# A change to a kernel

A Trainium2 kernel in raw Bass. Each change is traced through the code before it is run; then its result is given, and at the end why.

## The inputs

From the reference program:

~~~python
kernel_name = 'mk_xattn_seq_d1_seqx_r2_51e4e8'
~~~

The reference program's inputs, by name, type and shape:

~~~text
x: float32 [4, 2048, 640]
ctx_768: float32 [4, 154, 384]
L0_xattn_Wq: float32 [640, 640]
L0_xattn_Wk: float32 [384, 640]
L0_xattn_Wv: float32 [384, 640]
L0_xattn_Wq_ca: float32 [4, 640]
L0_xattn_Wk_ca: float32 [384, 640]
L0_xattn_Wv_ca: float32 [384, 640]
L0_xattn_Wout: float32 [640, 640]
L0_xattn_b_out: float32 [640]
~~~

## The kernel

This version passes the check below. Parts that the changes do not touch are left out, as marked.

~~~python
from contextlib import ExitStack
import numpy as np
import concourse.bass as bass
from concourse import mybir
F32 = mybir.dt.float32
F32R = mybir.dt.float32r
ACT = mybir.ActivationFunctionType
ALU = mybir.AluOpType
AX_X = mybir.AxisListType.X
B, S, HID = 4, 2048, 640
HEADS, DH = 8, 80
CAD, TOK, CTX = 384, 4, 154
KEYS = CTX - TOK
SCALE = float(DH) ** -0.5
P = 128
KT = HID // P
CT = CAD // P
CHUNK = 512
CHUNKS = S // CHUNK
ST = CHUNK // P
NST = S // P
VW = DH + 1
REM = KEYS - P
GRP = 4
KR = 120
# ... lines 26 to 29 left out
V_SHARED = [n for n in range(VT_HALF) if len(V_HEADS[n]) == 2]
ENC_W = max(KR * n % KEYS for n in range(VT_HALF)) + KR
HT = HEADS * TOK
# ... lines 33 to 36 left out
WIN = max(int(ROW_OF[CHUNK * i + CHUNK - 1]) - WIN0[i] + 1 for i in range(CHUNKS))
TILE_HEADS = [[h for h in range(HEADS) if h * DH < (j + 1) * P and (h + 1) * DH > j * P] for j in range(KT)]
PAIRS = [(j, h) for j in range(KT) for h in TILE_HEADS[j]]
PAIR_AT = {jh: n for n, jh in enumerate(PAIRS)}
BANK_HEADS = [[0, 1, 2], [3, 4, 5], [6, 7]]
def score_runs():
    runs = []
    for bank, heads in enumerate(BANK_HEADS):
        for j in range(KT):
            own = [h for h in TILE_HEADS[j] if h in heads]
            if own:
                runs.append((bank, j, own[0], len(own)))
    return runs
RUNS = score_runs()
SLOTS = S // P
def turns():
    order = []
    for s in range(SLOTS):
        c, t = divmod(s, ST)
# ... lines 56 to 64 stand in the diff
        order += [("o", s, 0), ("o", s, 1)]
    used, copied, use, bank = [0, 0], [0, 0], {}, 1
    for name in order:
        bank = name[2] if name[0] == "o" else 1 - bank
        use[name] = (bank, used[bank], copied[bank])
        used[bank] += 1
        copied[bank] += name[0] != "o"
# ... lines 72 to 81 left out
GX = CHUNKS * KT
# ... lines 83 to 85 left out
XT_STORES = [sum(m % XT_RING == n for m in range(KT, GX)) for n in range(XT_RING)]
XT_NTH = [sum(k % XT_RING == m % XT_RING for k in range(KT, m + 1)) for m in range(GX)]
Q0_MM = 3 * KT
RUNG = 16
DIFF = TOK - 1
YW = HEADS * DIFF
GYW = YW + TOK
SW = GYW + 1
PHASES, GROUPS = 2, 4
UNITS = CHUNKS * CT * GROUPS
# ... lines 96 to 114 stand in the diff
        order.append(("x", m))
        if m > KT and m % KT == 2:
            order.append(("g", m // KT - 1))
    return order + [("g", CHUNKS - 1)]
PIECES = turned_pieces()
E_W = GROUPS * CAD
def constants():
    ident = np.eye(P, dtype=np.float32)
    head_of = np.zeros((P, KT, HEADS), np.float32)
# ... lines 124 to 130 left out
    rem_of = np.zeros((KR, len(V_SHARED), 2), np.float32)
# ... lines 132 to 139 left out
class Steps:
    def __init__(self, eng, sem, rounds, per_round):
        self.eng, self.sem, self.base, self.per_round, self.n = eng, sem, rounds * per_round, per_round, 0
    def done(self, instruction):
        instruction.then_inc(self.sem, 1)
        self.n += 1
        self.eng.wait_ge(self.sem, self.base + self.n)
    def close(self):
        assert self.n == self.per_round, (self.n, self.per_round)
def cross_attention(nc, x, ctx, Wq, Wk, Wv, Wq_ca, Wk_ca, Wv_ca, Wout, b_out,
                    c_ident, c_head_of, c_block_of, c_pick, c_rem_of, c_last_row, c_hi_lo, c_spread, out):
    with ExitStack() as stack:
        def sb(name, shape, dt=F32):
            return stack.enter_context(nc.sbuf_tensor(name, shape, dt))
        def sem(name):
            return stack.enter_context(nc.semaphore(name))
# ... lines 156 to 160 left out
        wo_h, wo_l = sb("wo_h", [P, KT, HID], F32R), sb("wo_l", [P, KT, HID], F32R)
        vw2_b = sb("vw2_b", [3 * HT + 2, HID], F32R)
        vw2_all = nc.dram_tensor("vw2_all", (3, B * HT, HID), F32, kind="Internal").ap()
        gyw_b = sb("gyw_b", [P, len(PAIRS), GYW])
        gyw_all = nc.dram_tensor("gyw_all", (B, P, len(PAIRS) * GYW), F32, kind="Internal").ap()
        xc = sb("xc", [P, 2 * ST, HID])
        xt_h, xt_l = sb("xt_h", [P, KT, CHUNK], F32R), sb("xt_l", [P, KT, CHUNK], F32R)
        xt_raw = xt_l[:, :, :].bitcast(F32)
        xt_all = nc.dram_tensor("xt_all", (B * CHUNKS, P, KT * CHUNK), F32, kind="Internal").ap()
        y_all = sb("y_all", [P, NST, HEADS, SW + 3])
        y_flat = y_all[:, :, :, :].rearrange("p s h n -> p (s h n)")
        wk = y_flat[:, 0:CT * HID].rearrange("p (k n) -> p k n", k=CT)
        wv = y_flat[:, CT * HID:2 * CT * HID].rearrange("p (k n) -> p k n", k=CT)
        ca_rows4 = sb("ca_rows4", [TOK, CAD])
        ctx_in = sb("ctx_in", [P, 2, CAD])
        ca_hl = sb("ca_hl", [P, 2, CT, TOK])
# ... lines 177 to 183 stand in the diff
        z_norm = sb("z_norm", [WIN, CHUNKS * GROUPS, YW])
        s2_diff = sb("s2_diff", [WIN, 2, CHUNKS, YW])
        s2 = sb("s2", [WIN, CHUNKS, HT])
        s2_max = sb("s2_max", [WIN, CHUNKS * HEADS])
        p2 = sb("p2", [WIN, CHUNKS, HT])
        p2_rep = sb("p2_rep", [WIN, CHUNKS, 3, HT])
        p2_chunk = sb("p2_chunk", [WIN, 3 * HT])
        pick = sb("pick", [WIN, CHUNK])
        p2_rows = sb("p2_rows", [3 * HT + 2, 2, CHUNK], F32R)
        keys_h, keys_l = sb("keys_h", [P, len(PAIRS), KEYS], F32R), sb("keys_l", [P, len(PAIRS), KEYS], F32R)
        v_all = sb("v_all", [KR, 2, VT_HALF, 2, VW])
        qt_h, qt_l = sb("qt_h", [P, KT, CHUNK], F32R), sb("qt_l", [P, KT, CHUNK], F32R)
        neg_max = sb("neg_max", [P, 2, HEADS])
        o_rec = sb("o_rec", [P, HEADS])
        ot = sb("ot", [P, 2, 2, HID], F32R)
# ... lines 199 to 209 left out
        probs = work[:, at:at + HEADS * KEYS]
# ... lines 211 to 231 left out
        ps_t = stack.enter_context(nc.psum_tensor("ps_t", [P, 2, 512], F32))
        ps_s = stack.enter_context(nc.psum_tensor("ps_s", [P, 3, 512], F32))
        ps_w = stack.enter_context(nc.psum_tensor("ps_w", [P, 3, 512], F32))
# ... lines 235 to 257 left out
        max_full, max_free, cst_max, ca_full, ca_ready = (
            sem("max_full"), sem("max_free"), sem("cst_max"), sem("ca_full"), sem("ca_ready"))
# ... lines 260 to 263 left out
        s2_ready, e2_ready, p2_ready = sem("s2_ready"), sem("e2_ready"), sem("p2_ready")
        pick_in, p2c_ready = sem("pick_in"), sem("p2c_ready")
        vw2_out, vw2_in, t_high = sem("vw2_out"), sem("vw2_in"), sem("t_high")
        t_full, t_free = [sem("t_full0"), sem("t_full1")], [sem("t_free0"), sem("t_free1")]
        s_full, nmax_ready, p_ready = sem("s_full"), sem("nmax_ready"), sem("p_ready")
        ov_full, on_ready, ot_high, ot_low, y_full, ya_ready, y_ready = (
            sem("ov_full"), sem("on_ready"), sem("ot_high"), sem("ot_low"), sem("y_full"),
# ... lines 271 to 277 left out
        def bank_of(use):
            return T_USE[use][0]
        def filled(b, use):
            return b * T_USED[T_USE[use][0]] + T_USE[use][1] + 1
# ... lines 282 to 285 left out
        piece_bank = {piece: ps_t[:, n % 2, :] for n, piece in enumerate(PIECES)}
# ... lines 287 to 289 left out
        z_banks = [ps_s[0:WIN, 0, :], ps_w[0:WIN, 0, :]]
        def gy(bank):
            return ps_w[:, bank, 0:2 * HEADS * GYW].rearrange("p (t h n) -> p t h n", t=2, h=HEADS)
        def v_psum(n):
            wide = 2 * len(V_HEADS[n]) * DH
            bank = {1: ps_w[:, 0, :], 2: ps_w[:, 1, :], 3: ps_s[:, 2, :]}.get(n, ps_t[:, 1, :])
# ... lines 296 to 305 stand in the diff
            sp.dma_start(stage_w, Wq.rearrange("(k p) n -> p k n", p=P)).then_inc(su_wq_in, 16)
            sp.dma_start(wk, Wk_ca.rearrange("(k p) n -> p k n", p=P)).then_inc(su_in, 16)
            sp.dma_start(wv, Wv_ca.rearrange("(k p) n -> p k n", p=P)).then_inc(su_in, 16)
            sp.wait_ge(kv2_ready, 1)
            sp.dma_start(stage_w, Wout.rearrange("(k p) n -> p k n", p=P)).then_inc(su_wout_in, 16)
            sp.wait_ge(gyw_out, 16)
            for b in range(B):
# ... lines 313 to 318 left out
                sp.dma_start(ctx_in[0:REM, 1, :],
                             ctx[bass.ds(b, 1), P:KEYS, :].rearrange("a p n -> p (a n)")).then_inc(kv_in, 16)
                sp.dma_start(ca_rows4[:, :],
                             ctx[bass.ds(b, 1), KEYS:CTX, :].rearrange("a p n -> p (a n)")).then_inc(kv_in, 16)
# ... lines 323 to 325 left out
                sp.wait_ge(y_ready, START + b * NST)
# ... lines 327 to 329 left out
                for i in range(CHUNKS):
                    if i:
                        for kt in range(KT):
                            m = i * KT + kt
                            sp.wait_ge(xt_copied, b * GX + m + 1)
                            sp.dma_start(xt_all[bass.ds(b * CHUNKS + i, 1), :, kt * CHUNK:(kt + 1) * CHUNK].rearrange(
                                "a p n -> p (a n)"), xt[:, m % XT_RING, :]).then_inc(xt_stored[m % XT_RING], 16)
                    sp.wait_ge(gx_turned, b * GX + (i + 1) * KT)
# ... lines 338 to 341 left out
                def load_pick(c):
                    use = ("gather", c - 1)
                    sp.wait_ge(t_full[bank_of(use)], filled(b, use))
# ... lines 345 to 349 left out
                for c in range(1, CHUNKS):
# ... lines 351 to 356 left out
                    else:
                        use = ("q", c - 1, KT - 1)
                        sp.wait_ge(t_full[bank_of(use)], filled(b, use))
                    load_xt(c)
                    if c > 1:
                        sp.wait_ge(y_ready, START + b * SLOTS + (c - 1) * ST)
# ... lines 363 to 366 left out
        def _(pe):
# ... lines 368 to 417 left out
            for b in range(B):
                pe.wait_ge(kv_in, 16 * KV_LOADS * (b + 1))
                pe.wait_ge(y_ready, START + b * NST)
# ... lines 421 to 437 left out
                for n in V_ORDER:
                    if n == 1:
                        pe.wait_ge(ca_base_ready, PHASES * (b + 1))
# ... lines 441 to 445 left out
                def products(i, kt):
                    pe.wait_ge(xt_copied, b * GX + i * KT + kt + 1)
# ... lines 448 to 457 left out
                def piece_free(piece):
                    n = PIECES.index(piece)
                    if n >= 2:
                        kind, old = PIECES[n - 2]
                        if kind == "x":
                            pe.wait_ge(xt_copied, b * GX + old + 1)
                        else:
                            pe.wait_ge(g_ready, b * CHUNKS + old + 1)
                def turn_g(i):
                    pe.wait_ge(g_split, b * CHUNKS + i + 1)
                    piece_free(("g", i))
                    for t in range(ST):
                        last = turned(piece_bank[("g", i)][:, t * P:(t + 1) * P], gst[:, t, :, :].rearrange("p h k -> p (h k)"))
                    last.then_inc(gt_full, 1)
                def max_unit(u):
                    phase, q, ct, r, bank = unit(u)
                    if u >= M_BANKS:
                        pe.wait_ge(max_free, b * PHASES * UNITS + u - M_BANKS + 1)
                    else:
# ... lines 477 to 483 stand in the diff
                       True).then_inc(max_full, 1)
                def max_units(first, n):
                    for u in range(first, first + n):
                        max_unit(u)
                def queries0(n, count):
                    for n in range(n, min(n + count, KT * Q0_MM)):
                        j, r = divmod(n, Q0_MM)
                        kt, part = divmod(r, 3)
                        if r == 0 and j == 3:
                            pe.wait_ge(y_copied, 2 * CHUNKS * (b + 1))
                        elif r == 0 and j:
                            pe.wait_ge(q0_free, b * KT + min(j, 3))
                        if j == 0 and part == 0:
                            pe.wait_ge(xt_ready, b * CHUNKS * KT + kt + 1)
                        cols = slice(j * P, (j + 1) * P)
                        last = mm(q0_banks[j], (wq_h, wq_h, wq_l)[part][:, kt, cols], (xt_h, xt_l, xt_h)[part][:, kt, :],
# ... lines 500 to 506 stand in the diff
                        if kt == 0:
                            pe.wait_ge(xc_in[i % 2], 16 * (b * XC_LOADS + i // 2 + 1))
                        if m == 1:
# ... lines 510 to 532 stand in the diff
                        last = turned(ps_s[:, T_BANK, c * P:(c + 1) * P], cst[:, c, a, :])
                    last.then_inc(ca_full, 1)
                def scores(a, st):
                    if st == 0:
                        pe.wait_ge(ca_ready, b * PHASES + a + 1)
                        if a == 0:
                            pe.wait_ge(q0_free, b * KT + 4)
                            pe.wait_ge(g_ready, CHUNKS * (b + 1))
                    for p in range(2):
                        k = (a * NST + st) * 2 + p
                        if k >= 2:
                            pe.wait_ge(w_ready, b * PHASES * NST * 2 + k - 1)
                        for r in (2 * p, 2 * p + 1):
                            rows = slice(32 * r, 32 * r + 32)
                            last = mm(score_banks[p][:, r % 2, :], g[rows, st * P:(st + 1) * P], ca_mat[rows, a, :], True, True)
                        last.then_inc(sc_full, 1)
                def weigh(a, st):
                    n = a * NST + st
                    pe.wait_ge(w_ready, b * PHASES * NST * 2 + n * 2 + 2)
# ... lines 552 to 554 left out
                    if st == 0 and a:
                        pe.wait_ge(ssum_ready, b * PHASES + a)
# ... lines 557 to 560 left out
                def turn_z(a):
                    pe.wait_ge(ssum_ready, b * PHASES + a + 1)
                    if a == 0:
                        pe.wait_ge(p_ready, b * SLOTS + 1)
                    if a:
                        pe.wait_ge(w_ready, (b + 1) * PHASES * NST * 2)
# ... lines 567 to 569 left out
                tile0, chunk0 = b * SLOTS, b * CHUNKS
                def queries(c):
                    pe.wait_ge(ot_low, tile0 + c * ST - 1)
                    for j in range(KT):
                        use = ("q", c, j)
                        if j == 0:
                            pe.wait_ge(t_free[bank_of(use)], before(b, use))
                            pe.wait_ge(t_free[1 - bank_of(use)], before(b, ("q", c, 1)))
                        elif j > 1:
                            pe.wait_ge(t_free[bank_of(use)], before(b, use))
# ... lines 580 to 585 left out
                        last.then_inc(t_full[bank_of(use)], 1)
                def gather(c):
                    use = ("gather", c)
                    pe.wait_ge(pick_in, 16 * (chunk0 + c + 1))
                    pe.wait_ge(p2c_ready, chunk0 + c + 1)
                    pe.wait_ge(t_free[bank_of(use)], before(b, use))
                    mm(ps_t[0:3 * HT, bank_of(use), :], p2_chunk[:, :], pick[:, :], True, True).then_inc(t_full[bank_of(use)], 1)
                def tile_scores(s, banks=(0, 1, 2)):
                    c, t = divmod(s, ST)
                    if s and banks[0] == 0:
                        pe.wait_ge(p_ready, tile0 + s)
                    if s == 1 and banks[0] == 0:
                        pe.wait_ge(z_done, PHASES * b + 1)
                    seen = None
                    for bank, j, h0, hs in RUNS:
                        if bank not in banks:
                            continue
                        if s == 0 and bank < 2:
                            pe.wait_ge(max_free, b * PHASES * UNITS + PHASES * UNITS - 2 + bank)
                        elif s == 0:
                            pe.wait_ge(ca_ready, (b + 1) * PHASES)
                        elif t == 0:
                            pe.wait_ge(t_free[bank_of(("q", c, j))], copied(b, ("q", c, j)))
                        c0 = (h0 - BANK_HEADS[bank][0]) * KEYS
                        at = PAIR_AT[(j, h0)]
                        rows = slice(t * P, (t + 1) * P)
                        last = mm3(ps_s[:, bank, c0:c0 + hs * KEYS], qt_h[:, j, rows], qt_l[:, j, rows],
                                   keys_h[:, at:at + hs, :].rearrange("p h k -> p (h k)"),
                                   keys_l[:, at:at + hs, :].rearrange("p h k -> p (h k)"), bank != seen, True)
                        seen = bank
                    if banks[-1] == 2:
                        last.then_inc(s_full, 1)
                def turn_weights(s, parts):
                    if parts[0] == 0:
                        if s:
                            pe.wait_ge(ot_low, tile0 + s)
                        pe.wait_ge(p_ready, tile0 + s + 1)
                    for part in parts:
                        use = ("p", s, part)
                        bank = bank_of(use)
                        pe.wait_ge(t_free[bank], before(b, use))
# ... lines 627 to 629 left out
                        last.then_inc(t_full[bank], 1)
                def values(s):
                    banks = (2, 0)
                    for n in range(VT):
                        r, m = divmod(n, VT_HALF)
                        if n % GRP == 0:
                            use = ("p", s, n // GRP)
                            pe.wait_ge(t_free[bank_of(use)], copied(b, use))
                        if n == VT_HALF:
                            pe.wait_ge(ya_ready, START + tile0 + s)
                            if s == 0:
                                pe.wait_ge(z_done, PHASES * (b + 1))
# ... lines 642 to 646 left out
                def turn_o(s):
                    pe.wait_ge(on_ready, tile0 + s + 1)
                    for bank in range(2):
                        pe.wait_ge(t_free[bank], before(b, ("o", s, bank)))
                    for j in range(KT):
                        last = turned(ps_t_flat[:, j * P:(j + 1) * P], o_norm[:, j * P:(j + 1) * P])
                        if j in (3, 4):
                            last.then_inc(t_full[j - 3], 1)
                def project(s, half, kts=range(KT)):
                    c, t = divmod(s, ST)
                    if kts[0]:
                        pass
                    elif half == 0:
                        pe.wait_ge(ot_low, tile0 + s + 1)
                        if t == 0:
                            pe.wait_ge(t_free[bank_of(("gather", c))], copied(b, ("gather", c)))
                    else:
                        pe.wait_ge(y_ready, START + tile0 + s)
                    cols = slice(half * HALF, (half + 1) * HALF)
                    for kt in kts:
                        rows = slice(kt * P, (kt + 1) * P)
                        mm3(ps_w[:, half, 0:HALF], ot_h[:, s % 2, rows], ot_l[:, s % 2, rows], wo_h[:, kt, cols],
                            wo_l[:, kt, cols], kt == 0, False)
# ... lines 670 to 694 stand in the diff
                tile_scores(1, (1, 2))
                pe.wait_ge(vw2_in, 16 * 3 * (b + 1))
                for s in range(SLOTS):
                    c, t = divmod(s, ST)
                    if s and s + 1 < SLOTS:
# ... lines 700 to 711 stand in the diff
                    if s:
                        project(s - 1, 1, range(0, 2))
                    turn_o(s)
                    if s:
                        project(s - 1, 1, range(2, KT))
                project(SLOTS - 1, 0)
                project(SLOTS - 1, 1)
        @block.scalar
        def _(act):
            copy, exp = ACT.Copy, ACT.Exp
# ... lines 722 to 729 left out
            for b in range(B):
                act.dma_start(o_tile[b * TOK:(b + 1) * TOK, 1, 0:CAD], ctx[b, KEYS:CTX, :]).then_inc(su_in, 16)
# ... lines 732 to 736 left out
            for b in range(B):
                act.wait_ge(enc_full, b + 1)
                enc_psum = ps_t[:, 0, 0:CT * KEYS].rearrange("p (c k) -> p c k", c=CT)
                nc.scalar.activation(enc_t[:, :, 0:KEYS], enc_psum, copy).then_inc(enc_ready, 1)
                nc.scalar.activation(enc_t[:, :, KEYS:ENC_W], enc_psum[:, :, 0:ENC_W - KEYS], copy).then_inc(enc_ready, 1)
                for a in range(PHASES):
                    act.wait_ge(ca_base_full, b * PHASES + a + 1)
                    nc.scalar.activation(ca_mat[:, a, :], ps_w[:, a, 0:CAD], copy).then_inc(ca_base_ready, 1)
                for m, n in enumerate(V_ORDER):
                    act.wait_ge(v_full, VT_HALF * b + max(m + 1, 2))
                    for i in range(len(V_HEADS[n])):
                        last = nc.scalar.activation(v_all[:, :, n, i, 0:DH], v_psum(n)[:, :, i * DH:(i + 1) * DH], copy,
                                                    scale=rem_of[:, V_SHARED.index(n), i:i + 1] if n in V_SHARED else 1.0)
                    last.then_inc(vals_ready, 1)
                def copy_x(m):
                    i, kt = divmod(m, KT)
                    act.wait_ge(gx_turned, b * GX + m + 1)
                    slot = m % XT_RING
                    if m >= XT_RING:
                        old = m - XT_RING
                        act.wait_ge(gx_used, b * GX + old + 1)
# ... lines 758 to 762 left out
                def copy_y(i):
                    act.wait_ge(gx_used, b * GX + (i + 1) * KT)
                    for bank in range(2):
                        st = i * ST + 2 * bank
                        nc.scalar.activation(y_all[:, st:st + 2, :, 0:GYW], gy(bank), copy).then_inc(y_copied, 1)
# ... lines 768 to 773 left out
                for k in range(2):
                    act.wait_ge(stored[k], START + 16 * b * (SLOTS // 2))
                if b == 0:
                    act.wait_ge(vw2_out, 16 * 3)
                for m in range(GX):
                    i, kt = divmod(m, KT)
                    copy_x(m)
                    if 1 <= m <= KT:
                        act.wait_ge(xt_copied, b * GX + m)
# ... lines 783 to 797 left out
                tile0 = b * SLOTS
                def high(dst, use):
                    act.wait_ge(t_full[bank_of(use)], filled(b, use))
                    nc.scalar.activation(dst, ps_t[:, bank_of(use), :], copy).then_inc(t_high, 1)
                def x_high(c, kt):
                    act.wait_ge(xt_in, 16 * (b * (CHUNKS - 1) + c))
                    nc.scalar.activation(xt_h[:, kt, :], xt_raw[:, kt, :], copy).then_inc(xt_high, 1)
                def turned_weights(dst, src, use):
                    act.wait_ge(t_full[bank_of(use)], filled(b, use))
                    nc.scalar.activation(dst, src, copy).then_inc(t_free[bank_of(use)], 1)
                def remaining_weights(s):
# ... lines 809 to 825 stand in the diff
                    act.dma_start(out_rows[bass.ds(tile0 + s, 1)].rearrange("a p n -> p (a n)"),
                                  o_tile[:, s % 2, :]).then_inc(stored[s % 2], 16)
                for a in range(PHASES):
                    for st in range(NST):
                        n = a * NST + st
                        if a and st == 1:
                            act.wait_ge(w_used, (b * PHASES + a) * NST)
                            nc.scalar.activation(ssum[:, :], sums, copy).then_inc(ssum_ready, 1)
                        for p in range(2):
                            act.wait_ge(sc_full, (b * PHASES * NST + n) * 2 + p + 1)
                            if n >= E_BUFS:
# ... lines 837 to 844 stand in the diff
                nc.scalar.activation(p2[:, :, :], s2[:, :, :], exp, scale=SCALE).then_inc(e2_ready, 1)
                for s in range(SLOTS):
                    c, t = divmod(s, ST)
                    if t == ST - 1 and c + 1 < CHUNKS:
                        for j in range(KT):
                            high(qt_h[:, j, :], ("q", c + 1, j))
                    use = ("p", s, 0)
                    turned_weights(probs_t[0:KR, 0:GRP, :], ps_t[0:KR, bank_of(use), :].rearrange("p (r s) -> p r s", r=GRP), use)
                    if s + 1 < SLOTS:
                        weights(s + 1)
                    else:
                        remaining_weights(s)
# ... lines 857 to 861 left out
                    for bank in range(2):
                        act.wait_ge(t_full[bank], filled(b, ("o", s, bank)))
# ... lines 864 to 866 left out
            for k in range(2):
                act.wait_ge(stored[k], START + 16 * B * SLOTS // 2)
        @block.gpsimd
        def _(pool):
# ... lines 871 to 875 left out
        def _(dve):
# ... lines 877 to 891 left out
            v.tensor_copy(small_t, ps_s[:, 2, 0:n]).then_inc(su_turned_ready, 1)
# ... lines 893 to 940 left out
            for b in range(B):
# ... lines 942 to 957 left out
                for m in range(len(PAIRS) + 1):
                    if m < len(PAIRS):
                        j, h = PAIRS[m]
                        v.tensor_scalar(keys_h[:, m, :], k_psum(j), head_of[:, j, h:h + 1], None, ALU.mult).then_inc(keys_high, 1)
                    if m:
                        j, h = PAIRS[m - 1]
                        dve.wait_ge(keys_high, b * len(PAIRS) + m)
                        last = v.scalar_tensor_tensor(keys_l[:, m - 1, :], k_psum(j), head_of[:, j, h:h + 1],
                                                      keys_h[:, m - 1, :], ALU.mult, ALU.subtract)
                last.then_inc(keys_ready, 1)
                splits = Steps(dve, dve_split, b, CHUNKS)
                def split_g(i):
# ... lines 970 to 972 left out
                    st = i * ST
                    raw = y_all[:, st:st + ST, :, YW:GYW]
                    v.tensor_copy(gst[:, :, :, TOK:2 * TOK].bitcast(F32R), raw)
                    splits.done(v.tensor_copy(gst[:, :, :, 0:TOK].bitcast(F32R), raw))
                    v.tensor_tensor(gst[:, :, :, 2 * TOK:3 * TOK].bitcast(F32R), raw, gst[:, :, :, 0:TOK],
# ... lines 978 to 995 stand in the diff
                    dve.wait_ge(q0_high, b * KT + j + 1)
                    v.tensor_tensor(qt_l[:, j, :], q0_banks[j], qt_h[:, j, :], ALU.subtract).then_inc(q0_free, 1)
                per_chunk = CT * GROUPS
                for kt in range(KT):
# ... lines 1000 to 1020 stand in the diff
                def maximum(s):
                    dve.wait_ge(s_full, tile0 + s + 1)
                    v.tensor_reduce(neg_max[:, s % 2, 0:6].rearrange("p (a h) -> p a h", a=2),
                                    ps_s[:, 0:2, 0:3 * KEYS].rearrange("p a (h k) -> p a h k", h=3), AX_X, ALU.max)
                    steps.done(v.tensor_reduce(neg_max[:, s % 2, 6:8], ps_s[:, 2, 0:2 * KEYS].rearrange("p (h k) -> p h k", h=2),
                                               AX_X, ALU.max))
                    v.tensor_scalar(neg_max[:, s % 2, :], neg_max[:, s % 2, :], -SCALE, None, ALU.mult).then_inc(nmax_ready, 1)
                maximum(0)
                zs = Steps(dve, dve_z, b, 4)
                def head_means(a):
                    dve.wait_ge(z_full, b * PHASES + a + 1)
                    z = z_banks[a].rearrange("p (n k) -> p n k", k=32)
                    zs.done(v.reciprocal(z_rec[:, :], z[:, :, GYW]))
                    v.tensor_tensor(z_norm[:, :, :], z[:, :, 0:YW],
                                    z_rec[:, :].unsqueeze(2).broadcast_to([WIN, CHUNKS * GROUPS, YW]), ALU.mult).then_inc(z_done, 1)
                    dve.wait_ge(z_done, b * PHASES + a + 1)
# ... lines 1037 to 1039 left out
                def low(dst, high_part, use):
                    dve.wait_ge(t_high, b * T_HIGHS + T_HIGH[use] + 1)
                    v.tensor_tensor(dst, ps_t[:, bank_of(use), :], high_part, ALU.subtract).then_inc(t_free[bank_of(use)], 1)
# ... lines 1043 to 1047 left out
                shares = Steps(dve, dve_p2, b, 6)
                by_head = lambda a: a[:, :, :].rearrange("p w (h t) -> p (w h) t", t=TOK)
                spread_t = s2_max[:, :].unsqueeze(2).broadcast_to([WIN, CHUNKS * HEADS, TOK])
# ... lines 1051 to 1055 left out
                v.tensor_tensor(by_head(s2)[:, :, 1:TOK], diffs, spread_t[:, :, 0:DIFF], ALU.subtract).then_inc(s2_ready, 1)
                def pick_window(c):
                    v.tensor_copy(p2_chunk[:, :], p2_rep[:, c, :, :].rearrange("p r n -> p (r n)")).then_inc(p2c_ready, 1)
                def picked(c):
                    use = ("gather", c)
                    dve.wait_ge(t_full[bank_of(use)], filled(b, use))
                    steps.done(v.tensor_copy(p2_rows[0:3 * HT, c % 2, :], ps_t[0:3 * HT, bank_of(use), :]))
                    low_rows = slice(2 * HT, 3 * HT)
                    v.tensor_tensor(p2_rows[low_rows, c % 2, :], ps_t[low_rows, bank_of(use), :], p2_rows[low_rows, c % 2, :],
                                    ALU.subtract).then_inc(t_free[bank_of(use)], 1)
                def turned_weights(s):
                    use = ("p", s, 1)
                    dve.wait_ge(t_full[bank_of(use)], filled(b, use))
                    v.tensor_copy(probs_t[0:KR, GRP:2 * GRP, :],
                                  ps_t[0:KR, bank_of(use), :].rearrange("p (r s) -> p r s", r=GRP)).then_inc(t_free[bank_of(use)], 1)
                def normalise(s):
                    for r in range(2):
                        dve.wait_ge(ov_full, (tile0 + s) * 2 + r + 1)
                        o = ps_w[:, 2 if r == 0 else 0, 0:GRP * VW].rearrange("p (q v) -> p q v", q=GRP)
                        steps.done(v.reciprocal(o_rec[:, r * GRP:(r + 1) * GRP], o[:, :, DH]))
                        last = v.tensor_tensor(o_norm[:, r * HALF:(r + 1) * HALF].rearrange("p (q d) -> p q d", q=GRP),
                                               o[:, :, 0:DH],
                                               o_rec[:, r * GRP:(r + 1) * GRP].unsqueeze(2).broadcast_to([P, GRP, DH]), ALU.mult)
                    last.then_inc(on_ready, 1)
                def add_rows(s, half):
                    c, t = divmod(s, ST)
                    if half == 0:
                        dve.wait_ge(stored[s % 2], START + 16 * (b * (SLOTS // 2) + s // 2))
                        if t == 0:
                            dve.wait_ge(xc_in[c % 2], 16 * (b * XC_LOADS + XC_AT[c]))
                    dve.wait_ge(y_full, (tile0 + s) * 2 + half + 1)
# ... lines 1087 to 1117 stand in the diff
                    if c + 1 < CHUNKS:
                        for kt in X_AT[t]:
                            x_low(c + 1, kt)
                    dve.wait_ge(ot_high, tile0 + s + 1)
                    v.tensor_tensor(ot_l[:, s % 2, :], ps_t_flat[:, 0:HID], ot_h[:, s % 2, :], ALU.subtract).then_inc(ot_low, 1)
                    if s:
                        add_rows(s - 1, 1)
                add_rows(SLOTS - 1, 0)
                add_rows(SLOTS - 1, 1)
                steps.close()
# ... lines 1128 to 1130 left out
def kernel(**inputs):
# ... lines 1132 to 1136 left out
    for name, a in [(n, inputs[n]) for n in _INS] + [(n, consts[n]) for n in _CONSTS]:
        a = np.ascontiguousarray(a)
        arrays[f"in_{name}_dram"] = a
        args.append(nc.dram_tensor(f"in_{name}_dram", a.shape, mybir.dt.from_np(a.dtype), kind="ExternalInput").ap())
# ... lines 1141 to 1144 left out
~~~

## The check

Each version is built for the chip and then run in the instruction-level simulator with its race detector on. The run must end, and the outputs must be finite and agree with the reference within bounds. A version can fail by a data race, a semaphore race, a deadlock, NaN or inf, wrong values, a read of memory that it has not written, or a refusal by the build. The simulator fills memory that was never written with NaN and refuses most reads of bytes that still belong to an earlier tile. The race detector takes semaphore waits and drains, with what follows from them, as order. Queue order serves between TensorE's matmuls and transposes, except in the row-tile case below; on another engine it does not order a compute instruction's write after an earlier compute instruction's read, whatever the distance. It also counts as data races, when nothing orders them, two engines on one PSUM bank and 32-partition quadrant, reads included; two matmuls from different row tiles of one tiling mode into one bank and quadrant; and two Pool instructions in which different Q7 cores both read or both write the same 16 partitions, the cores being counted from each operand's start partition. A wait on an engine's compute instruction covers its earlier compute instructions. Most reads of SBUF or PSUM bytes last written under another tensor's name are refused, padding included.

## Change 1, to the kernel above

~~~diff
--- before.py
+++ after.py
@@ -56,9 +56,9 @@
         ahead = c + 1 < CHUNKS
         if t == ST - 1 and ahead:
             order += [("q", c + 1, j) for j in range(KT)]
+        if s == 1:
+            order.append(("gather", 0))
         order += [("p", s, part) for part in range(3)]
-        if s == 0:
-            order.append(("gather", 0))
         if ahead:
             if t == GATHER_AT:
                 order.append(("gather", c + 1))
@@ -96,19 +96,23 @@
 M_BANKS = 3
 T_BANK = 2
 E_BUFS = 2
-def unit_steps():
-    ahead, after, u = [(0, 0)] * (GX + 1), [(0, 0)] * (GX + 1), 0
-    for q in range(CHUNKS - 1):
-        for step, (n, table) in enumerate(((2, after), (3, after), (2, after), (3, ahead), (2, after))):
-            m = KT * q + KT + 3 + step
-            if m <= GX:
-                table[m] = (u, n)
-                u += n
-    return ahead, after, u
-UNITS_AHEAD, UNITS_AFTER, TAIL = unit_steps()
-UNITS_BEFORE_SPLIT, UNITS_BEFORE_LOW = 7, 10
-Q0_FILL = [0] * 8 + [4, 4, 4, 3, 0, 4, 4, 4, 3, 0, 4, 4, 4]
-Q0_TAIL, Q0_CHAIN = 2, 3
+UNITS_EARLY = 6
+def unit_order():
+    early, late = [], []
+    for q in range(CHUNKS):
+        units = [(ct, r) for ct in range(CT) for r in range(GROUPS)]
+        early += [(0, q, ct, r) for ct, r in units]
+        n = UNITS_EARLY if q + 2 < CHUNKS else 0
+        early += [(1, q, ct, r) for ct, r in units[:n]]
+        late += [(1, q, ct, r) for ct, r in units[n:]]
+    return early + late, len(early)
+UNIT_ORDER, PHASE0_UNITS = unit_order()
+UNIT_STEPS = {8: 4, 9: 4, 10: 4, 11: 3, 12: 3, 13: 4, 14: 4, 15: 4, 16: 3, 17: 3, 18: 4, 19: 4, 20: 4}
+UNITS_AHEAD_AT = (11, 16, 20)
+UNITS_BEFORE_SPLIT, UNITS_BEFORE_LOW = 12, 15
+Q0_FILL = [0] * 8 + [4, 4, 4, 3, 0, 4, 4, 4, 3, 0, 2, 2, 2]
+Q0_SPLIT, Q0_TURNED, Q0_PAIR, Q0_CHAIN = 9, 3, 3, 3
+UNITS_STEP = 3
 def turned_pieces():
     order = []
     for m in range(GX):
@@ -177,7 +181,7 @@
         cst = sb("cst", [P, CT, PHASES, P])
         ca_mat = sb("ca_mat", [P, PHASES, CAD], F32R)
         gst = sb("gst", [P, ST, HEADS, RUNG])
-        unit_max = sb("unit_max", [P, CT * GROUPS, CHUNKS])
+        unit_max = sb("unit_max", [P, PHASES, CT * GROUPS, CHUNKS])
         row_max = sb("row_max", [P, CT, GROUPS])
         ssum = sb("ssum", [P, CAD])
         z_rec = sb("z_rec", [WIN, CHUNKS * GROUPS])
@@ -296,10 +300,7 @@
             at = 2 * DH if n == VT_HALF - 1 else 0
             return bank[0:KR, at:at + wide].rearrange("p (r n) -> p r n", r=2)
         def unit(u):
-            phase, v = divmod(u, UNITS)
-            q, v = divmod(v, CT * GROUPS)
-            ct, r = divmod(v, GROUPS)
-            return phase, q, ct, r, ps_s[:, u % M_BANKS, :]
+            return (*UNIT_ORDER[u], ps_s[:, u % M_BANKS, :])
         @block.sync
         def _(sp):
             sp.dma_start(ident[:, :], c_ident).then_inc(su_wq_in, 16)
@@ -477,7 +478,7 @@
                         pe.wait_ge(keys_ready, b + 1)
                     if phase == 0 and ct == 0 and r == 0:
                         pe.wait_ge(g_ready, b * CHUNKS + q + 1)
-                    if phase and u % M_BANKS == T_BANK and u < UNITS + M_BANKS:
+                    if u % M_BANKS == T_BANK and PHASE0_UNITS <= u < PHASE0_UNITS + M_BANKS:
                         pe.wait_ge(ca_ready, b * PHASES + 1)
                     rows = slice(32 * r, 32 * r + RUNG * phase + 3 * TOK)
                     mm(bank, ca_mat[rows, phase, ct * P:(ct + 1) * P], g[rows, q * CHUNK:(q + 1) * CHUNK], True,
@@ -500,7 +501,7 @@
                                   r == 0, r == Q0_MM - 1)
                         if r == Q0_MM - 1:
                             last.then_inc(q0_full, 1)
-                done = 0
+                done, first = 0, 0
                 for m in range(GX + 1):
                     if m < GX:
                         i, kt = divmod(m, KT)
@@ -510,23 +511,28 @@
                             pe.wait_ge(vals_ready, VT_HALF * b + 2)
                         piece_free(("x", m))
                         turn_x(i % 2, kt, piece_bank[("x", m)], gx_turned)
-                    max_units(*UNITS_AHEAD[m])
+                    units = UNIT_STEPS.get(m, 0)
+                    if m in UNITS_AHEAD_AT:
+                        max_units(first, units)
                     if m >= 1:
                         i, kt = divmod(m - 1, KT)
                         products(i, kt)
                         if i and kt == 1:
                             turn_g(i - 1)
-                    max_units(*UNITS_AFTER[m])
+                    if m not in UNITS_AHEAD_AT:
+                        max_units(first, units)
+                    first += units
                     queries0(done, Q0_FILL[m])
                     done += Q0_FILL[m]
-                for u in range(TAIL, UNITS):
-                    n = Q0_MM * 3 - done if u == TAIL else Q0_TAIL if KT * Q0_MM - done > 3 * Q0_CHAIN else 0
-                    queries0(done, n)
-                    done += n
-                    max_unit(u)
-                    if u == TAIL + 2:
-                        turn_g(CHUNKS - 1)
-                queries0(done, Q0_CHAIN)
+                queries0(done, Q0_SPLIT)
+                turn_g(CHUNKS - 1)
+                done += Q0_SPLIT
+                queries0(done, Q0_TURNED)
+                done += Q0_TURNED
+                for u in range(first, PHASE0_UNITS, 2):
+                    max_units(u, 2)
+                    queries0(done, Q0_PAIR)
+                    done += Q0_PAIR
                 def turn_ca(a):
                     pe.wait_ge(cst_max, b * PHASES + a + 1)
                     for c in range(CT):
@@ -670,25 +676,31 @@
                     if kts[-1] == KT - 1:
                         mm(ps_w[:, half, 0:HALF], p2_rows[:, c % 2, t * P:(t + 1) * P], vw2_b[:, cols], False,
                            True).then_inc(y_full, 1)
+                queries0(done, Q0_CHAIN)
                 turn_ca(0)
                 queries0(done + Q0_CHAIN, KT * Q0_MM)
-                max_units(UNITS, 2)
+                max_units(PHASE0_UNITS, 2)
                 scores(0, 0)
+                first = PHASE0_UNITS + 2
                 for st in range(NST):
                     if st + 1 < NST:
                         scores(0, st + 1)
-                    max_units(UNITS + 2 + 3 * st, 3 if st + 1 < NST else 1)
+                    units = min(UNITS_STEP, PHASES * UNITS - first)
+                    max_units(first, units)
+                    first += units
                     weigh(0, st)
-                tile_scores(0, (0,))
-                turn_ca(1)
-                tile_scores(0, (1,))
+                    if st == 12:
+                        tile_scores(0, (0,))
+                    if st == 13:
+                        turn_ca(1)
+                        tile_scores(0, (1,))
                 scores(1, 0)
                 tile_scores(0, (2,))
                 for st in range(NST):
                     if st + 1 < NST:
                         scores(1, st + 1)
                     weigh(1, st)
-                    if st == 7:
+                    if st == 10:
                         turn_z(0)
                 tile_scores(1, (0,))
                 turn_z(1)
@@ -700,12 +712,12 @@
                         if t == ST - 1:
                             queries(c + 1)
                         tile_scores(s + 1)
+                    if s == 1:
+                        gather(0)
                     turn_weights(s, (0, 1))
                     if s:
                         project(s - 1, 0)
                     turn_weights(s, (2,))
-                    if s == 0:
-                        gather(0)
                     if c + 1 < CHUNKS and t == GATHER_AT:
                         gather(c + 1)
                     values(s)
@@ -809,17 +821,20 @@
                     use = ("p", s, 2)
                     turned_weights(probs_t[0:KR, 2 * GRP:VT, :],
                                    ps_t[0:KR, bank_of(use), 0:(VT - 2 * GRP) * P].rearrange("p (r s) -> p r s", s=P), use)
+                def weight(s, h):
+                    bank, c = h // 3, h % 3
+                    return nc.scalar.activation(probs[:, h * KEYS:(h + 1) * KEYS], ps_s[:, bank, c * KEYS:(c + 1) * KEYS], exp,
+                                                bias=neg_max[:, s % 2, h:h + 1], scale=SCALE)
                 def weights(s):
-                    if s:
-                        use = ("p", s - 1, 1)
-                        act.wait_ge(t_full[bank_of(use)], filled(b, use))
+                    use = ("p", s - 1, 1)
+                    act.wait_ge(t_full[bank_of(use)], filled(b, use))
+                    if s == 1:
+                        remaining_weights(s - 1)
                     act.wait_ge(nmax_ready, tile0 + s + 1)
                     for h in range(HEADS):
-                        if s and (h + 1) * KEYS > 2 * GRP * KR >= h * KEYS:
+                        if s > 1 and (h + 1) * KEYS > 2 * GRP * KR >= h * KEYS:
                             remaining_weights(s - 1)
-                        bank, c = h // 3, h % 3
-                        last = nc.scalar.activation(probs[:, h * KEYS:(h + 1) * KEYS], ps_s[:, bank, c * KEYS:(c + 1) * KEYS], exp,
-                                                    bias=neg_max[:, s % 2, h:h + 1], scale=SCALE)
+                        last = weight(s, h)
                     last.then_inc(p_ready, 1)
                 def store(s):
                     act.wait_ge(y_ready, START + tile0 + s + 1)
@@ -837,8 +852,12 @@
                                 act.wait_ge(w_used, b * PHASES * NST + n - E_BUFS + 1)
                             nc.scalar.activation(e_buf[n % E_BUFS][:, 2 * p:2 * p + 2, :], score_banks[p], exp,
                                                  scale=SCALE).then_inc(w_ready, 1)
-                        if a and st == 3:
-                            weights(0)
+                        if a and 1 <= st <= HEADS:
+                            if st == 1:
+                                act.wait_ge(nmax_ready, tile0 + 1)
+                            last = weight(0, st - 1)
+                            if st == HEADS:
+                                last.then_inc(p_ready, 1)
                 act.wait_ge(w_used, (b + 1) * PHASES * NST)
                 nc.scalar.activation(ssum[:, :], sums, copy).then_inc(ssum_ready, 1)
                 act.wait_ge(s2_ready, START + b + 1)
@@ -978,18 +997,19 @@
                                     ALU.subtract).then_inc(g_split, 1)
                 def unit_maxima(first, n):
                     for u in range(first, first + n):
-                        _, q, ct, r, bank = unit(u)
+                        a, q, ct, r, bank = unit(u)
                         dve.wait_ge(max_full, b * PHASES * UNITS + u + 1)
                         n = ct * GROUPS + r
-                        v.tensor_reduce(unit_max[:, n, q:q + 1], bank, AX_X, ALU.max).then_inc(max_free, 1)
+                        v.tensor_reduce(unit_max[:, a, n, q:q + 1], bank, AX_X, ALU.max).then_inc(max_free, 1)
                 maxima = Steps(dve, dve_max, b, 2 * PHASES)
                 def place_maxima(a):
-                    dve.wait_ge(max_free, b * PHASES * UNITS + (a + 1) * UNITS)
-                    maxima.done(v.tensor_reduce(row_max[:, :, :].rearrange("p c r -> p (c r)"), unit_max[:, :, :], AX_X, ALU.max))
+                    dve.wait_ge(max_free, b * PHASES * UNITS + (PHASE0_UNITS, PHASES * UNITS)[a])
+                    maxima.done(v.tensor_reduce(row_max[:, :, :].rearrange("p c r -> p (c r)"), unit_max[:, a, :, :], AX_X, ALU.max))
                     at = RUNG * a + 3 * TOK
                     high, low = by_rung[:, :, a, :, at], by_rung[:, :, a, :, at + 1]
                     maxima.done(v.tensor_scalar(high.bitcast(F32R), row_max[:, :, :], -1.0, None, ALU.mult))
                     v.scalar_tensor_tensor(low.bitcast(F32R), row_max[:, :, :], -1.0, high, ALU.mult, ALU.subtract).then_inc(cst_max, 1)
+                def take_ca(a):
                     dve.wait_ge(ca_full, b * PHASES + a + 1)
                     v.tensor_copy(ca_mat[:, a, :], ps_s[:, T_BANK, 0:CAD]).then_inc(ca_ready, 1)
                 def q0_lows(j):
@@ -1000,21 +1020,26 @@
                     dve.wait_ge(xt_high, b * CHUNKS * KT + kt + 1)
                     v.tensor_tensor(xt_l[:, kt, :], xt[:, kt, :], xt_h[:, kt, :], ALU.subtract).then_inc(xt_ready, 1)
                 split_g(0)
+                first = 0
                 for i in range(1, CHUNKS):
-                    first = (i - 1) * per_chunk
+                    chunk = per_chunk + (UNITS_EARLY if i < CHUNKS - 1 else 0)
                     unit_maxima(first, UNITS_BEFORE_SPLIT)
                     split_g(i)
-                    unit_maxima(first + UNITS_BEFORE_SPLIT, UNITS_BEFORE_LOW - UNITS_BEFORE_SPLIT)
-                    q0_lows(i - 1)
-                    unit_maxima(first + UNITS_BEFORE_LOW, per_chunk - UNITS_BEFORE_LOW)
+                    if i < CHUNKS - 1:
+                        unit_maxima(first + UNITS_BEFORE_SPLIT, UNITS_BEFORE_LOW - UNITS_BEFORE_SPLIT)
+                        q0_lows(i - 1)
+                        unit_maxima(first + UNITS_BEFORE_LOW, chunk - UNITS_BEFORE_LOW)
+                    first += chunk
                 splits.close()
-                unit_maxima(UNITS - per_chunk, UNITS_BEFORE_SPLIT)
+                q0_lows(2)
+                unit_maxima(first, per_chunk)
+                place_maxima(0)
                 q0_lows(3)
-                unit_maxima(UNITS - per_chunk + UNITS_BEFORE_SPLIT, per_chunk - UNITS_BEFORE_SPLIT)
-                place_maxima(0)
+                take_ca(0)
                 q0_lows(4)
-                unit_maxima(UNITS, UNITS)
+                unit_maxima(PHASE0_UNITS, PHASES * UNITS - PHASE0_UNITS)
                 place_maxima(1)
+                take_ca(1)
                 maxima.close()
                 tile0 = b * SLOTS
                 steps = Steps(dve, dve_tile, b, CHUNKS + 3 * SLOTS)
@@ -1087,31 +1112,31 @@
                     cols = slice(half * HALF, (half + 1) * HALF)
                     v.tensor_tensor(o_tile[:, s % 2, cols], ps_w[:, half, 0:HALF], xc[:, c % 2 * ST + t, cols],
                                     ALU.add).then_inc((ya_ready, y_ready)[half], 1)
-                maximum(1)
-                dve.wait_ge(e2_ready, b + 1)
-                shares.done(v.tensor_reduce(s2_max[:, :], by_head(p2), AX_X, ALU.add))
-                shares.done(v.reciprocal(s2_max[:, :], s2_max[:, :]))
-                shares.done(v.tensor_tensor(by_head(p2), by_head(p2), spread_t, ALU.mult))
-                for r in range(3):
-                    last = v.tensor_copy(p2_rep[:, :, r, :], p2[:, :, :])
-                last.then_inc(p2_ready, 1)
-                shares.close()
-                dve.wait_ge(p2_ready, b + 1)
-                pick_window(0)
                 for s in range(SLOTS):
                     c, t = divmod(s, ST)
                     if t == ST - 1 and c + 1 < CHUNKS:
                         for j in range(KT):
                             low(qt_l[:, j, :], qt_h[:, j, :], ("q", c + 1, j))
-                    if s and s + 1 < SLOTS:
+                    if s + 1 < SLOTS:
                         maximum(s + 1)
+                    if s == 1:
+                        picked(0)
                     if c + 1 < CHUNKS and t == GATHER_AT:
                         pick_window(c + 1)
                     turned_weights(s)
+                    if s == 0:
+                        dve.wait_ge(e2_ready, b + 1)
+                        shares.done(v.tensor_reduce(s2_max[:, :], by_head(p2), AX_X, ALU.add))
+                        shares.done(v.reciprocal(s2_max[:, :], s2_max[:, :]))
+                        shares.done(v.tensor_tensor(by_head(p2), by_head(p2), spread_t, ALU.mult))
+                        for r in range(3):
+                            last = v.tensor_copy(p2_rep[:, :, r, :], p2[:, :, :])
+                        last.then_inc(p2_ready, 1)
+                        shares.close()
+                        dve.wait_ge(p2_ready, b + 1)
+                        pick_window(0)
                     if s:
                         add_rows(s - 1, 0)
-                    if s == 0:
-                        picked(0)
                     if c + 1 < CHUNKS and t == GATHER_AT:
                         picked(c + 1)
                     normalise(s)
~~~

### Trace

1. The hunks in order.
 - `turns()`: ("gather", 0) moves from slot 0, after its "p" uses, to slot 1, before its "p" uses; this shifts the ps_t banks and counts.
 - Unit tables: UNIT_ORDER, PHASE0_UNITS, UNIT_STEPS, Q0_* and UNITS_*.
 - `unit_max` gains a PHASES dimension.
 - `unit(u)` looks up UNIT_ORDER; ps_s bank is u % 3.
 - `max_unit`: the ca_ready guard is moved to PHASE0_UNITS.
 - PE main loop and tail: unit and query interleaving.
 - PE phase loops: turn_ca, tile_scores(0) and turn_z(0) move.
 - PE slots: gather(0) moves to s == 1.
 - ACT: `weight` is split out, `weights` changes, and slot 0's exps spread over a = 1, st 1..8.
 - DVE: unit_maxima, place_maxima/take_ca, the chunk loop, and shares, pick_window(0) and picked(0) move.

2. Unit counts. CHUNKS=4, CT*GROUPS=12, UNITS=48. Early holds 12+6, 12+6, 12, 12 = 60, and late holds 6+6+12+12 = 36. Total 96, PHASE0_UNITS=60. UNIT_STEPS sums to 18 (m 8..12), 18 (13..17) and 12 (18..20) = 48. The tail runs 48..59 in pairs. DVE takes 18, 18, 12, then 12 = 60, then 36. Both sides walk 0..95 in the same order.

3. Query counts. Q0_FILL has 21 entries and sums to 15+15+6 = 36. Then 9 gives 45 (j=2 ends), 3 gives 48, six pairs of 3 give 66, the chain gives 69, and the rest 75. j=3 starts at 45 with y_copied >= 8(b+1); j=4 starts at 60 with q0_free >= 3. DVE runs `q0_lows(2)` before units 48..59, so j=4 is not starved.

4. Can PE and DVE lock in the chunk loop? At m=11 units 12..14 come ahead and query j=0 ends. At m=12 turn_g(1) needs g_split 2, which DVE gives after units 0..11. Units 15..17 need max_free up to 15, and DVE reduces 0..14 before `q0_lows(0)`. Second round: units 30..32 at m=16, turn_g(2) at m=17 after split_g(2), which follows unit 29. Third: units 36..47 by m=20, then split_g(3), then turn_g(3). No cycle in the printed lines; the ACT order in 783 to 797 is left out.

5. Early phase-1 units read ca_mat[:, 1, :] and g. The ca_base_ready wait PHASES*(b+1) covers both bases, and g_ready q+1 was awaited by the phase-0 units of the same q. ca_mat[:, 1, :] is rewritten only by take_ca(1), after max_free reaches 96. unit_max[:, a, n, q] is written for all 12 n and 4 q before each reduction: every phase-0 entry lies below 60. row_max is rewritten in place_maxima(1) after a DVE self-wait on max_free 96, which covers the earlier reads.

6. T_BANK. Unit 59 uses bank 2 and is reduced before cst_max, so turn_ca(0) is safe. Unit 62 (62 % 3 = 2) waits for ca_ready, and 60 <= 62 < 63 holds. Units 62..95 are 34, issued 3 per st, so st=11 takes the last one. At st=12 tile_scores(0,(0,)) waits max_free 94, and unit 93 is the last on bank 0. Bank 1 waits 95 and unit 94 is its last. turn_ca(1) waits cst_max 2, after unit 95. These close.

7. Slot 0's weights. ACT issues heads 0..7 at st 1..8, with nmax_ready at st 1. p_ready comes at st 8, and PE's turn_z(0), which waits for it, sits after weigh(1,10). scores(1,9) is issued before weigh(1,8), so ACT reaches st 8. Where `probs` lies within work is left out. For s=1 `remaining_weights(0)` runs before any head is written, after the last transpose of slot 0's weights.

8. DVE slot order. maximum(1), turned_weights(0), shares, pick_window(0), normalise(0), then at s=1 maximum(2), picked(0). Steps total: 16 maxima + 32 + 4 = 52 = CHUNKS + 3*SLOTS. PE's gather(0) needs p2c_ready 1, given in slot 0. project(0,0) waits for gather(0)'s copy and comes after gather(0), so there is no cycle.

9. Bank assignment from `turns()`. Starting with bank=1, slot 0 gives p0→0, p1→1, p2→0, then o→0 and o→1. Slot 1: `bank = 1 - bank` gives gather 0→bank 0, then p→1, 0, 1. Gather 0 is now the first use of ps_t bank 0 after slot 0's turned output. What frees that output?

10. `copied[bank] += name[0] != "o"`: "o" uses add nothing to the count that t_free carries. Their release is ot_low. DVE's `v.tensor_tensor(ot_l[:, s % 2, :], ps_t_flat[:, 0:HID], ot_h...)` reads columns 0..639, thus all of bank 0, and raises ot_low; the printed ACT loop waits for t_full of each o bank just before ot_high. PE waits for it in turn_weights: `if s: pe.wait_ge(ot_low, tile0 + s)`, and in queries. gather has only pick_in, p2c_ready and t_free.

11. Does another wait cover it? Between turn_o(0) and gather(0) PE issues only tile_scores(2), since t=1 skips queries and the project calls are behind `if s`. tile_scores(2) waits p_ready tile0+2, from weights(1) on ACT, which precedes ACT's wait for the o banks in slot 0. p2c_ready 1 comes from pick_window(0), ahead of normalise(0) and ot_low on DVE. t_free on bank 0 counts p(0,0) and p(0,2), both released before turn_o(0) itself. pick_in is a load with no need of slot 0's output. The ot_low wait sits in turn_weights(1, (0,1)), just after gather(0).

12. So gather(0)'s matmul writes ps_t[0:3*HT, 0, :], 96 partitions of bank 0, unordered with DVE's ot_low read of the same bytes and with ACT's read for ot_high. The Trainium skill's PSUM page calls a TensorE write beside a VectorE or ScalarE access in one bank and quadrant a collision. The old position was safe: gather(0) came before turn_o(0), with its bank's earlier copies counted. Later gathers follow turn_weights in their slot and so follow ot_low.

13. Weighing. Unit order, counts, banks of ps_s and the share chain hold together, and no hang shows. The missing order in step 12 exists on every schedule in batch 0, whether or not timing makes the values go wrong. The forecast is a data race on ps_t bank 0 between gather(0) and the reads of slot 0's transposed output.

Verdict before the run: it fails with a data race (chance of passing: 5 in 100).

### Result

The version failed with a data race.

~~~text
PsumBankConflict: PSUM bank conflict (core 0): PE WRITE(ps_t) and the earlier Activation READ(ps_t) both use PSUM bank 0, partitions 0-31, and nothing orders them: the earlier instruction is Activation instruction #156 and engine PE is only synchronized with Activation instructions through #153.
Prior Instruction I-11794 : ACT Activation wait:S[t_full1]>=2 out=[dt.float32r@ot_set:[[2560, 128], [1, 640]]] in=[dt.float32@ps_t_set:[[1024, 128], [1, 640]], 0, 1, 0] func=ActivationFunctionType.Copy  update:S[ot_high]++1
Current Instruction I-1535 :  PE Matmult wait:S[t_free0]>=3 out=[dt.float32@ps_t_set:[[1024, 96], [1, 512]]] in=[dt.float32@pick_set:[[512, 97], [1, 512]], dt.float32@p2_chunk_set:[[96, 97], [1, 96]]] start_tensor_calc=True stop_tensor_calc=True tile_size=(128, 128) tile_position=(0, 0)  update:S[t_full0]++1
~~~

## Trying a fix

Steps 10 to 12 found this. The "Current Instruction" is `gather(0)`, whose only printed semaphore is `t_free0` at 3. The "Prior Instruction" is Activation #156, the 640-column read that raises `ot_high`; PE is synchronized only through #153. `ot_low` at `tile0 + 1` must precede the matmul.

~~~diff
--- before.py
+++ after.py
@@ -714,4 +714,5 @@
                         tile_scores(s + 1)
                     if s == 1:
+                        pe.wait_ge(ot_low, tile0 + 1)
                         gather(0)
                     turn_weights(s, (0, 1))
~~~

DVE raises `ot_low` for slot 0 after waiting for `ot_high`, so the new wait orders both reads of bank 0 before the matmul. Neither read needs `gather(0)` in the printed lines, and `turn_weights(1, (0, 1))` already asks for the same count, so no cycle shows. No count or bank moves. Later gathers follow that wait in their slots. The left-out order on SP and a fault in later slots or batches remain the risk. Chance of passing: 86 in 100.

The patched version passed the check.

The run confirms that the added wait closes the race and that the check shows no further fault; the patched version was not run on a chip. It cures the fault and keeps the whole change, giving up only an overlap of `gather(0)` with slot 0's reads. No other printed gather needs mending. The cause's "only printed semaphore is `t_free0`" is false: that line also prints `S[t_full0]++1`; `t_free0` is its only wait.

## Why change 1 failed

The rule is in the check's terms and on the Trainium skill's PSUM page: two engines on one bank and quadrant need order, reads included. A use counted on `ot_low` is not released through `t_free`.

Before the change, `gather(0)` ran ahead of `turn_o(0)`, so slot 0's output was not yet in the bank.

On a chip the code would be exposed too (not run): that page has a TensorE write beside a ScalarE read raise `PSUM_COLLISION` and spoil the read, and the matmul could also overwrite output not yet read.

The trace in hindsight. The forecast of a data race was right. Steps 9 to 12 hold; these steps decided it.

Step 11 counts two bank 0 releases, p(0,0) and p(0,2), while the message waits for 3. The body of `before` is left out, so the 3 is not explained by printed lines; "o" uses still add none.

Step 4 left the ACT order open and step 7 the place of `probs`. The patched version passes the check with both unchanged, which settles them for the simulator.

To carry over. When a use of a rotating PSUM bank moves past another use whose release is counted on a different semaphore, list the bank's last readers and check that something orders them before the moved write: a wait on their semaphore, or a wait that follows from it. A wait just after the write does not serve.
